# A change to a kernel

A Trainium2 kernel in raw Bass. Each change is traced through the code before it is run; then its result is given, and at the end why.

## The inputs

From the reference program:

~~~python
kernel_name = 'mk_recurrent_d1_jaxref_r4_062429'
_drawn_inputs = setup_inputs
def setup_inputs(seed: int=0):
    np.random.seed(seed)
    _w = jnp.asarray
    def _L0_attn_setup():
        import jax, jax.numpy as jnp
        import numpy as np
        DIM = 256
        NUM_HEADS = 16
        DIM_HEAD = DIM // NUM_HEADS
        NORM = DIM_HEAD ** (-0.5)
        key = jax.random.key(seed)
        k0, k1, k2, k3 = jax.random.split(key, 4)
        B, N = (2, 512)
        x = jax.random.normal(k0, (B, N, DIM), dtype=jnp.float32)
        Wq = jax.random.normal(k1, (NUM_HEADS, DIM_HEAD, DIM_HEAD), dtype=jnp.float32) * DIM_HEAD ** (-0.5)
        Wp = jax.random.normal(k2, (DIM, DIM), dtype=jnp.float32) * DIM ** (-0.5)
        bp = jax.random.normal(k3, (DIM,), dtype=jnp.float32) * 0.01
        return {'x': x, 'Wq': Wq, 'Wp': Wp, 'bp': bp}
    _L0_attn_in = _L0_attn_setup()
    def _L0_ffn_setup():
        import jax, jax.numpy as jnp
        import numpy as np
        import math
        BETA = 0.9
        THRESHOLD = 1.0
        NUM_STEPS = 5
        ALPHA = 2.0
        @jax.custom_vjp
        def spike_fn(u):
            return (u > 0).astype(u.dtype)
        def _spike_fwd(u):
            return (spike_fn(u), u)
        def _spike_bwd(u, g):
            s = jnp.pi / 2.0 * ALPHA * u
            return (g * (ALPHA / 2.0) / (1.0 + s * s),)
        spike_fn.defvjp(_spike_fwd, _spike_bwd)
        key = jax.random.key(seed)
        k1, k2, k3 = jax.random.split(key, 3)
        n_embd = 256
        x = jax.random.normal(k1, (4, 512, n_embd), dtype=jnp.float32)
        W_fc = jax.random.normal(k2, (4 * n_embd, n_embd), dtype=jnp.float32) / math.sqrt(n_embd)
        W_proj = jax.random.normal(k3, (n_embd, 4 * n_embd), dtype=jnp.float32) / math.sqrt(4 * n_embd)
        return {'x': x, 'W_fc': W_fc, 'W_proj': W_proj}
    _L0_ffn_in = _L0_ffn_setup()
    _d = {'L0_attn_x': _L0_attn_in['x'], 'L0_attn_Wq': _L0_attn_in['Wq'], 'L0_attn_Wp': _L0_attn_in['Wp'], 'L0_attn_bp': _L0_attn_in['bp'], 'L0_ffn_W_fc': _L0_ffn_in['W_fc'], 'L0_ffn_W_proj': _L0_ffn_in['W_proj']}
    _x0 = _d['L0_attn_x']
    _d['L0_attn_x'] = jax.random.normal(jax.random.fold_in(jax.random.key(seed), 1), (16, 1024, 256), dtype=_x0.dtype)
    del _x0
    return _d
def setup_inputs(seed=0):
    import zlib
    import numpy as np
    out = dict(_drawn_inputs(seed))
    spreads = {}
    factors = {'L0_attn_bp': 8.0}
    for name, (base, spread) in spreads.items():
        noise = np.random.default_rng([zlib.crc32(name.encode()), seed]).standard_normal(out[name].shape)
        drawn = base * np.exp(spread * noise) if base else spread * noise
        out[name] = jnp.asarray(drawn.astype(out[name].dtype))
    for name, factor in factors.items():
        out[name] = (out[name] * factor).astype(out[name].dtype)
    return out
~~~

## The kernel

This version passes the check below. Parts that the changes do not touch are left out, as marked.

~~~python
from contextlib import ExitStack
from concourse import mybir
FP32 = mybir.dt.float32
FP16 = mybir.dt.float16
BF16 = mybir.dt.bfloat16
INT32 = mybir.dt.int32
ALU = mybir.AluOpType
ACT = mybir.ActivationFunctionType
AX = mybir.AxisListType
B, N, D = 16, 1024, 256
H, DH = 16, 16
F = 4 * D
P = 128
TT = N // P
KD = D // P
KF = F // P
HALF = 512
NH = N // HALF
G = 4
NG = H // G
UNITS = NH * NG
STEPS = UNITS * TT
STRIP = P // G
# ... lines 24 to 29 stand in the diff
BASES = (0, 64)
ROWS = 64 + 49
LN_EPS = 1e-5
BETA, THRESHOLD, SPIKE_STEPS = 0.9, 1.0, 5
QS = 1024.0
SCORE_SCALE = 4.0 / (QS * QS)
TWO_CROW = 0x6C006C00
CROW = 4096.0
SHIFT = 15.5
R2MAX = 130.0
XS = 1024.0
WS = 4096.0
HS = 64.0
RS = 1024.0
WMAX = 15.0
W2MAX = 3.5
def spike_thresholds():
    import numpy as np
    def count(y):
        mem, spikes = np.float32(0), 0
        for _ in range(SPIKE_STEPS):
            reset = np.float32(mem - np.float32(THRESHOLD) > 0)
            mem = np.float32(np.float32(np.float32(BETA) * mem) + y) - reset * np.float32(THRESHOLD)
            spikes += int(mem - np.float32(THRESHOLD) > 0)
        return spikes
    found = []
    for k in range(1, SPIKE_STEPS + 1):
        low, high = 0, int(np.float32(64.0).view(np.int32))
        while high - low > 1:
            mid = (low + high) // 2
            low, high = (low, mid) if count(np.int32(mid).view(np.float32)) >= k else (mid, high)
        found.append(float(np.int32(high).view(np.float32)))
    return found
FC, Y, PROJ, XT, Q, C = "fc", "y", "proj", "xt", "q", "c"
# ... lines 64 to 74 stand in the diff
    return n % 3
# ... lines 76 to 82 stand in the diff
    second = [[(0, Y, 0), (0, FC, 8), (0, Y, 1)], [(-1, PROJ, 3), (0, Y, 1), (0, Y, 0)]]
    if first:
        early = [[(0, FC, k) for k in range(AHEAD, KF)], [None] + [(0, FC, k) for k in range(AHEAD, KF - 1)]]
        second = [[(0, Y, 0), (0, FC, 8), (0, Y, 1)], [(0, FC, 7), (0, Y, 1), (0, Y, 0)]]
    return [(early, [12] * len(early[0])), (second, [60, 48]),
# ... lines 88 to 97 stand in the diff
    slots, ends = [[] for _ in TURNS], {}
    begins = stretches(first, last)
    for n, (pair, lengths) in enumerate(streams(first, last)):
        if not pair[0]:
            continue
        starts = slot_starts(begins[n], begins[n + 1], lengths)
        pieces = []
        for rows, groups in enumerate(pair):
            at = 0
            for group in groups:
                if group is None:
                    at += 12
                    continue
                kind = group[1]
                for i in range(PIECES[kind]):
                    pieces.append((at, rows, group, i))
                    at += COLUMNS[kind]
        opened = {pair[1][0]}
        for at, rows, group, i in sorted(pieces):
            kind = group[1]
            slot = [index for start, index in starts if start <= at + 1e-6][-1]
            own = [other for other in pieces if other[2] == group]
            later = group in opened or any(other[0] < at - COLUMNS[kind] * i for other in own if other[1] != rows)
            if exact:
                if i == PIECES[kind] - 1 and later:
                    slots[slot].append(group + (None, 0, True, True))
            else:
                slots[slot].append(group + (rows, i, not later, later))
            if i == PIECES[kind] - 1 and later:
                ends[group] = slot + 0.99
        if last:
            continue
        whole = []
# ... lines 131 to 138 stand in the diff
                ends[(1, kind, k)] = slot + 0.98
    if exact:
        for pieces in slots:
            pieces.sort(key=lambda piece: piece[2] if piece[1] == Y else 0)
    ahead = [(0, FC, k) for k in range(AHEAD)] if first else []
    for group in ahead:
        ends[group] = -1.0 + 0.1 * group[2]
    return ahead, slots, ends
def placed(first, last, at):
    usual, own = stretches(False, False), stretches(first, last)
    n = max(n for n in range(4) if usual[n] <= at)
    return own[n] + (at - usual[n]) * (own[n + 1] - own[n]) / (usual[n + 1] - usual[n])
class Signals:
    def __init__(self, sem, way):
        self.x_in = sem(f"{way}_x_in")
        self.x_again = sem(f"{way}_x_again")
        self.out_done = sem(f"{way}_out_done")
        self.q_out = sem(f"{way}_q_out")
        self.c_out = sem(f"{way}_c_out")
        self.scored = sem(f"{way}_scored")
        self.pv_done = sem(f"{way}_pv_done")
        self.exp_done = sem(f"{way}_exp_done")
        self.xhi_set = sem(f"{way}_xhi_set")
        self.xnt_set = sem(f"{way}_xnt_set")
        self.y_set = sem(f"{way}_y_set")
        self.th_set = sem(f"{way}_th_set")
        self.stat_set = sem(f"{way}_stat_set")
        self.aggr_set = sem(f"{way}_aggr_set")
        self.xn_set = sem(f"{way}_xn_set")
        self.relu_set = sem(f"{way}_relu_set")
        self.hhi_set = sem(f"{way}_hhi_set")
        self.fc_taken = self.hhi_set if way == "bounded" else self.relu_set
        self.qhi_set = sem(f"{way}_qhi_set")
        self.qlo_set = sem(f"{way}_qlo_set")
        self.c_set = sem(f"{way}_c_set")
        self.min_set = sem(f"{way}_min_set")
        self.cnt_link = sem(f"{way}_cnt_link")
        self.gate_set = sem(f"{way}_gate_set")
        self.acct_set = sem(f"{way}_acct_set")
        self.recip_set = sem(f"{way}_recip_set")
        self.scaled_set = sem(f"{way}_scaled_set")
        self.split_set = sem(f"{way}_split_set")
        self.res_set = sem(f"{way}_res_set")
        self.s_set = sem(f"{way}_s_set")
        self.comb_link = sem(f"{way}_comb_link")
        self.comb_set = sem(f"{way}_comb_set")
        self.veps_set = sem(f"{way}_veps_set")
        self.rstd_set = sem(f"{way}_rstd_set")
        self.rsq_set = sem(f"{way}_rsq_set")
        self.h_set = sem(f"{way}_h_set")
        self.sq_set = sem(f"{way}_sq_set")
# ... lines 190 to 198 left out
def build(nc, x, wq_t, wq_e, wp_s, bp, wfc_t, wfc_rows, wproj_t, consts, q_scratch, c_scratch, q_own_scratch,
# ... lines 200 to 204 left out
    with ctx:
# ... lines 206 to 210 left out
        w_proj = sb("w_proj", [P, KF, D], FP32)
# ... lines 212 to 243 left out
        h_t = sb("h_t", [P, KF, HALF], FP32)
# ... lines 245 to 268 left out
        proj_stage = res[:, :, :, :].rearrange("p a b n -> p (a b n)").rearrange("p (k f) -> p k f", k=KF)
# ... lines 270 to 290 left out
        def emptied(s, kind, b, k):
            return {FC: (s.fc_taken, b * 16 + (k + 1)), Y: (s.y_set, b * 4 + (k + 1)), PROJ: (s.s_set, b * 4 + (k + 1)),
                    XT: (s.xnt_set, b * 4 + (k + 1)), Q: (s.qlo_set, b * 4 + (k + 1)), C: (s.c_set, b * 2 + (k + 1))}[kind]
        def stack_parts(odd, at):
            parts, base = q_scratch.rearrange("(i w) s e n -> w s e i n", w=2)[odd], BASES[odd]
            return [(stack[base + row:base + row + DH, at, :], parts[part, :, at, :])
                    for stack, order in ((key_stack, (0, 0, 1)), (query_stack, (0, 1, 0))) for row, part in zip((0, 16, 33), order)]
        block = ctx.enter_context(nc.Block())
        def batches(eng, body):
            body(0, 0, True, False)
            with nc.Fori(1, B - LAP, LAP, engines=(eng.engine,), hint_back_edge=True) as b:
                for n in range(LAP):
                    body(b + n, (1 + n) % 2, False, False)
            body(B - 1, (B - 1) % 2, False, True)
        def in_general(eng, run):
            eng.wait_ge(bounded.out_done, B * 32 + 16)
# ... lines 307 to 311 left out
        def _(sp):
# ... lines 313 to 325 left out
            def run(s, exact):
                stack_loads = 16 * (4 if exact else 14)
                def load_x(b):
                    wait_apart(sp, s.pe_done[XT], b * 4)
                    wait_apart(sp, s.vones_set, b * 4)
                    sp.dma_start(x_tok[:, :, :], x_v[b, :, :, :]).then_inc(s.x_in, 16)
                def store_q(b):
# ... lines 333 to 340 left out
                    for part, q in enumerate((q_hi, q_lo)):
# ... lines 342 to 346 left out
                def load_stack(b, g, odds=(0, 1)):
# ... lines 348 to 361 left out
                    for odd, base in enumerate(BASES):
# ... lines 363 to 370 left out
                def place_max(b):
# ... lines 372 to 375 left out
                    for half in range(NH):
                        for odd, base in enumerate(BASES):
# ... lines 378 to 380 left out
                def load_checks():
                    sp.wait_ge(s.pe_done[XT], B * 4)
                    sp.wait_ge(s.vones_set, B * 4)
# ... lines 384 to 401 left out
                def body(b, parity, first, last):
                    if exact:
                        place_max(b)
                    elif last:
                        load_checks()
                    if not last and not first:
# ... lines 408 to 411 left out
                    if last:
# ... lines 413 to 424 left out
                for part in range(2):
                    sp.wait_ge(s.comb_set, (B - 1) * 4 + 3 + part)
                    sp.dma_start(out_v[B - 1, :, 4 + 2 * part:6 + 2 * part, :], x_out[:, 2 * part:2 * part + 2, :]).then_inc(s.out_done, 16)
                sp.wait_ge(s.out_done, B * 32 + 16)
# ... lines 429 to 431 left out
        def _(pe):
            def run(s, exact):
                def product(out, a, b, first=True, last=True):
                    for n, (x, y) in enumerate(TERMS):
                        ins = nc.tensor.matmul(out, a(x), b(y), start=first and n == 0, stop=last and n == 2)
                    return ins
                def half_piece(b, parity, kind, k, rows, i, begins, ends, bank):
                    here = slice(64 * rows, 64 * rows + 64)
                    x, y = TERMS[i % 3]
                    if kind == FC:
                        half, f, part = k // KF, k % KF, i // 3
# ... lines 443 to 446 left out
                    if kind == Y:
                        t, f = i // 24, i // 3 % KF
# ... lines 449 to 454 left out
                    if begins and i == 0:
                        pe.wait_ge(s.res_set, b * 8 + (4 * half + 4))
# ... lines 457 to 459 left out
                def tail_pair(k, pair):
                    for t in range(2):
                        col = (2 * k + t) % 4 * P
                        ins = product(aux[BANK[PROJ][k]][:, t * D:(t + 1) * D], lambda x: res16[:, x, 1, pair, col:col + P],
                                      lambda x: w_p16[:, x, pair, :], pair == 0 and t == 0, pair == 1 and t == 1)
                    return ins
                def half_ready(b, kind, k):
                    return s.half_done[kind], b * COUNT[kind] + (k + 1 - (AHEAD if kind == FC else 0))
                def whole_group(b, parity, kind, k, bank):
                    half = k // KF if kind == FC else k // 2
                    cols = slice(half * HALF, (half + 1) * HALF)
                    if kind == FC:
                        f = k % KF
# ... lines 473 to 479 left out
                    elif kind == Y:
                        for t in range(2):
                            col = (2 * k + t) % 4 * P
                            for f in range(KF):
                                if t == 0:
                                    pe.wait_ge(s.h_set, b * 16 + (8 * half + f + 1))
                                ins = nc.tensor.matmul(bank[:, t * D:(t + 1) * D], h_t[:, f, col:col + P], w_proj[:, f, :],
                                                       start=f == 0, stop=f == KF - 1)
                    elif kind == PROJ:
                        pe.wait_ge(s.res_set, b * 8 + (4 * half + 4))
# ... lines 490 to 498 left out
                    elif kind == XT:
# ... lines 500 to 504 left out
                    elif kind == Q:
# ... lines 506 to 517 left out
                def sums(b, at, upto):
                    while at < upto:
                        step, low = at // 2, at % 2
                        high = 2 if at // 2 == (at + 1) // 2 and at + 1 < upto else low + 1
                        unit, j = step // TT, step % TT
                        half, g = unit // NG, unit % NG
                        if j == 0 and low == 0:
                            wait(pe, s.acct_set, b * 8 + unit)
# ... lines 526 to 560 left out
                def score_tile(b, tile):
                    unit, j = tile // (2 * TT), tile // 2 % TT
                    half, g = unit // NG, unit % NG
# ... lines 564 to 573 left out
                for n, (kind, k) in enumerate(prep_groups(exact)):
# ... lines 575 to 591 left out
                def body(b, parity, first, last):
                    ahead, slots, _ = plan(first, last, exact)
# ... lines 594 to 596 left out
                    if first:
                        holder = {bank: (0,) + group for bank, group in held.items()}
                    elif exact:
                        holder = {0: (-1, PROJ, 1), 1: (-1, Y, 2), 2: (-1, Y, 3)}
                    else:
                        holder = {0: (0, FC, 0), 1: (-1, Y, 2), 2: (-1, Y, 3)}
                    def bank_free(group):
                        offset, kind, k = group
                        bank = bank_of(kind, k, first and offset == 0)
                        before, of, which = holder[bank]
                        pe.wait_ge(*emptied(s, of, b + before, which))
                        holder[bank] = group
                        return aux[bank]
                    def side(piece):
                        offset, kind, k, rows, i, begins, ends = piece
                        if begins and i == 0:
                            if first and not exact and (kind, k) == (Y, 0):
                                pe.wait_ge(proj_split, 2)
                            if first and not exact and (kind, k) == (PROJ, 0):
                                pe.wait_ge(wp_split, 2)
                            bank_free(piece[:3])
                        bank = aux[bank_of(kind, k, first and offset == 0)]
                        if rows is None:
                            whole_group(b + offset, (parity + offset) % 2, kind, k, bank)
                            return
                        if ends and i == 0:
                            pe.wait_ge(*half_ready(b + offset, kind, k))
                        ins = half_piece(b + offset, (parity + offset) % 2, kind, k, rows, i, begins, ends, bank)
                        if ends and i == PIECES[kind] - 1:
                            ins.then_inc(s.pe_done[kind], 1)
                        if begins and i == PIECES[kind] - 1:
                            ins.then_inc(s.half_done[kind], 1)
                    if first and not exact:
                        pe.wait_ge(fc_split, 2)
                    for group in ahead:
                        bank = bank_free(group)
                        whole_group(b, parity, group[1], group[2], bank)
                    if first and not exact:
                        pe.wait_ge(wp_split, 3)
                    for (at, length), pieces in zip(TURNS, slots):
                        if at >= LAG:
                            sums(b, at - LAG, at - LAG + length)
                        elif not first:
                            sums(b - 1, 2 * STEPS + at - LAG, 2 * STEPS + at - LAG + length)
                        score_tile(b, at)
                        score_tile(b, at + 1)
                        early = len(pieces) if length == 3 else len(pieces) * 3 // 5
                        for piece in pieces[:early]:
                            side(piece)
                        score_tile(b, at + 2)
                        for piece in pieces[early:]:
                            side(piece)
                        if length == 4:
                            score_tile(b, at + 3)
                        if last and not exact and at == TURNS[-3][0]:
                            for (kind, k), free in zip(TAIL, ((s.y_set, B * 4), (s.s_set, (B - 1) * 4 + 2))):
                                pe.wait_ge(*free)
                                pe.wait_ge(s.res_set, b * 8 + 6)
                                tail_pair(k, 0)
                batches(pe, body)
                sums(B - 1, 2 * STEPS - LAG, 2 * STEPS)
                for (kind, k), free in zip(TAIL, ((s.y_set, B * 4), (s.s_set, (B - 1) * 4 + 2))):
                    if exact:
                        pe.wait_ge(*free)
                        whole_group(B - 1, (B - 1) % 2, kind, k, aux[BANK[kind][k]])
                    else:
                        pe.wait_ge(s.res_set, B * 8)
                        tail_pair(k, 1).then_inc(s.pe_done[PROJ], 1)
            run(bounded, False)
            in_general(pe, run)
        @block.scalar
        def _(act):
            def run(s, exact):
                def x_hi(k, bank):
                    chunk, half = k % 2, k // 2
                    act.wait_ge(s.pe_done[XT], k + 1)
                    nc.scalar.activation(xn_t16[0][:, 0, chunk, half * HALF:(half + 1) * HALF], bank[:, :], ACT.Copy,
                                         scale=XS).then_inc(s.xhi_set, 1)
                def tanh(b, k):
                    act.wait_ge(s.cnt_link, b * 20 + (k + 1) * 5)
                    nc.scalar.activation(y_sb[:, k % 2, :], cnt[:, k, :], ACT.Tanh, scale=0.5 / SPIKE_STEPS).then_inc(s.th_set, 1)
                if not exact:
                    act.wait_ge(wq_in, H * 16)
                    nc.scalar.activation(w_q16[:, 0, :, :], w_q[:, :, :], ACT.Copy, scale=WS).then_inc(wq_split, 1)
                if not exact:
                    for k in range(4):
                        x_hi(k, aux[prep_bank(k)])
                if not exact:
                    act.wait_ge(fc_staged, 16)
                    nc.scalar.activation(w_fc16[:, 0, :, :], fc_stage, ACT.Copy, scale=WS).then_inc(fc_split, 1)
                else:
                    act.wait_ge(folded, 2)
                    nc.scalar.activation(w_p[:, :, :], fold_bank, ACT.Copy).then_inc(fold_again, 1)
                def relu_ahead(k):
                    act.wait_ge(s.pe_done[FC], k + 1)
                    wait(act, s.h_set, k - 1)
                    nc.scalar.activation(r[:, k % 2, :], aux[bank_of(FC, k, True)][:, :], ACT.Relu, scale=HS ** 0.5 / (XS * WS)).then_inc(s.relu_set, 1)
                if not exact:
                    act.wait_ge(folded, 1)
                    nc.scalar.activation(w_p16[:, 0, :, :], fold_bank, ACT.Copy, scale=WS).then_inc(wp_split, 1)
                    act.wait_ge(s.q_out, 64)
                    for dst, src in stack_parts(1, slice(0, G // 2)):
                        act.dma_start(dst, src).then_inc(s.stack_in[0], 16)
                    for k in range(2):
                        relu_ahead(k)
# ... lines 702 to 710 stand in the diff
                            act.wait_ge(s.scored, b * 128 + (tile + 1))
                            wait(act, s.pv_done, b * 128 + (2 * ((tile - NE) // 2) + 2))
                            nc.scalar.activation(e[:, tile % NE, :, :], scores[tile % 2][:, :, :], ACT.Exp,
                                                 scale=4.0 if exact else SCORE_SCALE).then_inc(s.exp_done, 1)
                        for k, when in after:
                            if when == turn:
                                tanh(b - (k < 0), k % 4)
                batches(act, body)
                for k in range(2, 4):
                    tanh(B - 1, k)
            run(bounded, False)
            in_general(act, run)
        @block.vector
        def _(dve):
            nc.vector.memset(w_q[:, :, :], 0.0).then_inc(w_set, 1)
            nc.vector.memset(w_fold[:, :, :], 0.0).then_inc(w_set, 1)
            nc.vector.memset(minus_half[:, :], -0.5).then_inc(w_set, 1)
            nc.vector.memset(key_row[0], TWO_CROW).then_inc(key_row_set, 1)
            dve.wait_ge(const_in, 16)
            nc.vector.tensor_copy(head_sum[:, :, :], const[:, P:P + KD * H].rearrange("p (k h) -> p k h", k=KD)).then_inc(w_set, 1)
            nc.vector.memset(c_min[:, :], 0.0).then_inc(c_init, 1)
            nc.vector.memset(used[:, :], 0.0).then_inc(used_set, 1)
            def run(s, exact):
                def ln_stats(b, t):
                    if t == 0:
                        dve.wait_ge(s.x_in, b * 16 + 16)
                        wait(dve, s.xn_set, b * 8)
                    nc.vector.bn_stats(stats[:, t, :], x_tok[:, t, :]).then_inc(s.stat_set, 1)
                    if t == TT - 1:
                        wait_apart(dve, s.rstd_set, b)
                        wait_apart(dve, s.stat_set, b * 8 + 8)
                        for u in range(TT):
                            nc.vector.bn_aggr(mean_var[:, u, :], stats[:, u, :]).then_inc(s.aggr_set, 1)
                def ln_apply(b, t):
                    dve.wait_ge(s.rstd_set, b + 1)
                    nc.vector.tensor_scalar(x_tok[:, t, :], x_tok[:, t, :], mean_var[:, t, 0:1], rstd[:, t:t + 1],
                                            ALU.subtract, ALU.mult).then_inc(s.xn_set, 1)
                def q_split(b, k, bank):
                    chunk, half = k % 2, k // 2
                    cols = slice(half * HALF, (half + 1) * HALF)
                    dve.wait_ge(s.pe_done[Q], b * 4 + (k + 1))
                    if exact:
                        wait(dve, s.q_out, b * 32)
                        nc.vector.tensor_scalar(q_own[:, chunk, cols], bank[:, :], 1.0, None, ALU.mult).then_inc(s.qlo_set, 1)
                        return
                    wait(dve, s.q_out, b * 64)
                    wait(dve, s.sq_set, b * 4)
                    nc.vector.tensor_scalar(q_hi[:, chunk, cols], bank[:, :], QS / (XS * WS), None, ALU.mult).then_inc(s.qhi_set, 1)
                    dve.wait_ge(s.qhi_set, b * 4 + (k + 1))
                    nc.vector.scalar_tensor_tensor(q_lo[:, chunk, cols], bank[:, :], QS / (XS * WS), q_hi[:, chunk, cols],
                                                   ALU.mult, ALU.subtract).then_inc(s.qlo_set, 1)
                def c_rows(b, k, bank):
                    dve.wait_ge(s.pe_done[C], b * 2 + (k + 1))
# ... lines 764 to 772 left out
                def x_split(b, parity, k, bank):
                    chunk, half = k % 2, k // 2
                    cols = slice(half * HALF, (half + 1) * HALF)
                    wait(dve, s.pe_done[FC], (b - 1) * 16)
                    dve.wait_ge(s.pe_done[XT], b * 4 + (k + 1))
# ... lines 778 to 788 left out
                def y_out(b, k, bank):
                    wait(dve, s.gate_set, b * 4 + (k - 1))
                    dve.wait_ge(s.pe_done[Y], b * 4 + (2 * (k // 2) + 2))
                    nc.vector.tensor_scalar(y_sb[:, k % 2, :], bank[:, :], 1.0 if exact else 1.0 / (HS * WS), None, ALU.mult) \
                        .then_inc(s.y_set, 1)
# ... lines 794 to 802 left out
                def relu(b, k, bank, ahead):
                    if not ahead:
                        dve.wait_ge(s.pe_done[FC], b * 16 + (k + 1))
# ... lines 806 to 810 left out
                    wait(dve, s.pe_done[Y], b * 4 + (2 * (k // KF)))
                    dve.wait_ge(s.relu_set, b * 16 + (k + 1))
                    nc.vector.scalar_tensor_tensor(h_t16[:, 0, k % KF, :], bank[:, :], HS ** 0.5 / (XS * WS), r[:, k % 2, :],
                                                   ALU.mult, ALU.mult).then_inc(s.hhi_set, 1)
                def spikes(b, k, levels):
                    if levels[0] == 0:
                        dve.wait_ge(s.y_set, b * 4 + (k + 1))
# ... lines 818 to 825 left out
                def gate(b, k):
                    dve.wait_ge(s.th_set, b * 4 + (k + 1))
                    nc.vector.scalar_tensor_tensor(cnt[:, k, :], y_sb[:, k % 2, :], 1.0, cnt[:, k, :], ALU.add, ALU.mult).then_inc(s.gate_set, 1)
                def take_sums(b, unit):
                    wait(dve, s.scaled_set, b * 8 + unit)
                    if unit % 2 == 0:
                        wait(dve, s.res_set, b * 8 + unit)
                    dve.wait_ge(s.pv_done, b * 128 + (unit + 1) * 2 * TT)
                    nc.vector.transpose(acc_t[:, :, :].rearrange("p c r -> p (c r)"), acc[:, :]).then_inc(s.acct_set, 1)
                def normalise(b, unit):
                    own, sums = (slice(DH, STRIP), 0) if unit % 2 else (slice(0, DH), DH)
                    dve.wait_ge(s.acct_set, b * 8 + (unit + 1))
                    nc.vector.reciprocal(recip[:, :, :], acc_t[:, :, sums:sums + 1]).then_inc(s.recip_set, 1)
                    dve.wait_ge(s.recip_set, b * 8 + (unit + 1))
                    nc.vector.tensor_tensor(scaled_t[:, :, own], acc_t[:, :, own],
                                            recip[:, :, :].broadcast_to((P, HALF // STRIP, DH)), ALU.mult).then_inc(s.scaled_set, 1)
                def split_sums(b, pair):
                    wait(dve, s.pe_done[PROJ], (b - 1) * 4 + (2 * (pair // 2) + 2))
                    dve.wait_ge(s.scaled_set, b * 8 + (2 * pair + 2))
                    if exact:
                        nc.vector.transpose(res[:, pair // 2, pair % 2, :],
                                            scaled_t[:, :, :].rearrange("p c r -> p (c r)")).then_inc(s.res_set, 2)
# ... lines 848 to 852 left out
                def turn_sums(b, pair):
# ... lines 854 to 856 left out
                    for x in range(2):
                        nc.vector.transpose(res16[:, x, pair // 2, pair % 2, :],
                                            scaled_t16[:, x, :, :].rearrange("p c r -> p (c r)")).then_inc(s.res_set, 1)
                def add_bias(b, k, bank):
                    dve.wait_ge(s.pe_done[PROJ], b * 4 + (k + 1))
# ... lines 862 to 868 left out
                    ins.then_inc(s.s_set, 1)
                def combine(b, k):
                    dve.wait_ge(s.s_set, b * 4 + (k + 1))
# ... lines 872 to 889 left out
                def reduce_bounds():
# ... lines 891 to 901 left out
                    nc.vector.tensor_scalar(used[:, 3:4], used[:, 3:4], 1.0 / WMAX, None, ALU.mult).then_inc(used_set, 1)
                    dve.wait_ge(s.min_set, B * 2)
                    nc.vector.tensor_scalar(used[0:H, 4:5], c_min[:, 0:1], -CROW / (QS * QS * (R2MAX + SHIFT)), None, ALU.mult) \
                        .then_inc(used_set, 1)
                    dve.wait_ge(used_set, 11)
                    nc.vector.tensor_reduce(used_most[:, :], used[:, :], AX.X, ALU.max).then_inc(used_set, 1)
                def set_flag():
                    dve.wait_ge(flag_in, 16)
                    nc.vector.tensor_reduce(used_all[:, 0:1], used_all, AX.X, ALU.max).then_inc(flag_part, 1)
                    dve.wait_ge(flag_part, 1)
                    nc.vector.tensor_scalar(flag[:, :], used_all[:, 0:1], 1.0, None, ALU.is_gt).then_inc(flag_set, 1)
                if exact:
                    for base in BASES:
                        for stack in q_rows:
                            nc.vector.memset(stack[base:base + 33, :, :], 0.0).then_inc(cleared, 1)
                    nc.vector.memset(pick_max, 0.0).then_inc(cleared, 1)
                    dve.wait_ge(cleared, 5)
                    for base in BASES:
                        nc.vector.memset(pick_max[base + 32:base + 33, :], 1.0).then_inc(cleared, 1)
                for t in range(TT):
                    ln_stats(0, t)
                for t in range(TT):
                    ln_apply(0, t)
                if not exact:
                    dve.wait_ge(wq_split, 1)
                    nc.vector.scalar_tensor_tensor(w_q16[:, 1, :, :], w_q[:, :, :], WS, w_q16[:, 0, :, :],
                                                   ALU.mult, ALU.subtract).then_inc(wq_split, 1)
                for n, (kind, k) in enumerate(prep_groups(exact)):
                    bank = aux[prep_bank(n)]
                    if kind == XT and exact:
                        x_split(0, 0, k, bank)
                    if kind == XT and not exact:
                        x_lo(0, 0, k, bank)
                    if kind == Q:
                        q_split(0, k, bank)
                    if kind == C:
                        dve.wait_ge(c_init, 1)
                        c_rows(0, k, bank)
                if not exact:
                    split_lo(w_fc16, fc_stage, fc_split)
                def body(b, parity, first, last):
                    _, _, ends = plan(first, last, exact)
                    if exact:
                        row_maxima(b)
                    tasks = []
                    def usual(at):
                        return placed(first, last, at)
                    for (offset, kind, k), at in ends.items():
                        bank = aux[bank_of(kind, k, first and offset == 0)]
                        if kind == FC:
                            tasks.append((at, relu, (b, k, bank, first and not exact and k < 2)))
# ... lines 953 to 959 stand in the diff
                            tasks.append((at, q_split, (b + 1, k, bank)))
                        if kind == C:
                            tasks.append((at, c_rows, (b + 1, k, bank)))
                    if not first:
                        for k in range(2, 4):
# ... lines 965 to 976 stand in the diff
                    if not last:
                        (stats_at, stats_by), (apply_at, apply_by) = ((0.6, 0.3), (3.0, 0.3)) if first else ((4.4, 0.55), (9.3, 0.5))
                        for t in range(TT):
                            tasks.append((stats_at + stats_by * t, ln_stats, (b + 1, t)))
                            tasks.append((apply_at + apply_by * t, ln_apply, (b + 1, t)))
                    elif not exact:
                        tasks.append((usual(17.0), reduce_bounds, ()))
                        tasks.append((usual(24.0), set_flag, ()))
                    if first and not exact:
                        tasks.append((-0.85, split_fold, ()))
                        tasks.append((-0.65, split_lo, (w_proj16, proj_stage, proj_split)))
                    for unit in range(-1, UNITS - 1):
                        of, which = (b, unit) if unit >= 0 else (b - 1, UNITS - 1)
                        at = len(BLOCKS) * (unit + 1) + 1.4
                        if unit >= 0 or not first:
# ... lines 992 to 998 stand in the diff
                        task(*args)
                batches(dve, body)
                for k in range(2, 4):
                    gate(B - 1, k)
                take_sums(B - 1, UNITS - 1)
                normalise(B - 1, UNITS - 1)
                split_sums(B - 1, UNITS // 2 - 1)
                turn_sums(B - 1, UNITS // 2 - 1)
                for kind, k in TAIL:
                    add_bias(B - 1, k, aux[BANK[kind][k]])
                    combine(B - 1, k)
            run(bounded, False)
            in_general(dve, run)
        @block.gpsimd
        def _(pool):
            nc.gpsimd.memset(v_ones[:, :, :, :], 1.0).then_inc(v_set, 1)
            pool.wait_ge(v_set, 1)
            nc.gpsimd.memset(key_row[1], TWO_CROW).then_inc(v_set, 1)
            pool.wait_ge(v_set, 2)
            def run(s, exact):
                def inv_std(b):
                    wait(pool, s.xn_set, b * 8)
                    wait_apart(pool, s.aggr_set, b * 8 + 8)
                    nc.gpsimd.tensor_scalar(var_eps[:, :], mean_var[:, :, 1], LN_EPS, None, ALU.add).then_inc(s.veps_set, 1)
                    pool.wait_ge(s.veps_set, b + 1)
                    nc.gpsimd.tensor_tensor(rstd[:, :], var_eps[:, :], minus_half[:, :], ALU.pow).then_inc(s.rstd_set, 1)
                def square_q(b, k):
                    chunk, half = k % 2, k // 2
                    cols = slice(half * HALF, (half + 1) * HALF)
                    pool.wait_ge(s.qhi_set, b * 4 + (k + 1))
                    wait(pool, s.pe_done[C], b * 2)
                    nc.gpsimd.tensor_tensor(q_sq[:, chunk, cols], q_hi[:, chunk, cols], q_hi[:, chunk, cols], ALU.mult).then_inc(s.sq_set, 1)
                def place_v(b, g):
                    wait(pool, s.pv_done, (b - 1) * 128 + (NG + g + 1) * 2 * TT)
                    wait_apart(pool, s.xn_set, b * 8 + 8)
                    at = 16 * (g % 2)
                    nc.gpsimd.tensor_copy(v_ones[:, :, G * g:G * g + G, at:at + DH],
                                          x_tok[:, :, G * g * DH:(G * g + G) * DH].rearrange("p t (h e) -> p t h e", h=G)).then_inc(s.vones_set, 1)
                def square_h(b, k):
                    f = k % KF
                    pool.wait_ge(s.relu_set, b * 16 + (k + 1))
                    wait(pool, s.pe_done[Y], b * 4 + (2 * (k // KF)))
                    tile = r[:, k % 2, :]
                    if exact:
                        nc.gpsimd.tensor_tensor(h_t[:, f, :], tile, tile, ALU.mult).then_inc(s.h_set, 1)
                        return
                    wait(pool, s.h_set, b * 16 + k)
                    nc.gpsimd.tensor_tensor(r_squared[:, :], tile, tile, ALU.mult).then_inc(s.rsq_set, 1)
                    pool.wait_ge(s.hhi_set, b * 16 + (k + 1))
                    pool.wait_ge(s.rsq_set, b * 16 + (k + 1))
                    nc.gpsimd.tensor_tensor(h_t16[:, 1, f, :], r_squared[:, :], h_t16[:, 0, f, :], ALU.subtract).then_inc(s.h_set, 1)
                def square_weights():
                    pool.wait_ge(checks_in, 2 * 16)
                    pool.wait_ge(s.q_out, B * 64)
                    pool.wait_ge(s.sq_set, B * 4)
# ... lines 1054 to 1063 left out
                def body(b, parity, first, last):
                    _, _, ends = plan(first, last, exact)
                    tasks = []
                    for (offset, kind, k), at in ends.items():
                        if kind == FC:
                            tasks.append((at, square_h, (b, k)))
                        if kind == Q and not exact:
                            tasks.append((at, square_q, (b + 1, k)))
                    if not last:
                        tasks.append((2.8 if first else 8.6, inv_std, (b + 1,)))
                        tasks += [(len(BLOCKS) * (NG + g + 1) + 1.4, place_v, (b + 1, g)) for g in range(NG)]
                    elif not exact:
                        tasks.append((placed(first, last, 11.0), square_weights, ()))
                    for _, task, args in sorted(tasks, key=lambda task: task[0]):
# ... lines 1078 to 1081 left out
def kernel(L0_attn_x, L0_attn_Wq, L0_attn_Wp, L0_attn_bp, L0_ffn_W_fc, L0_ffn_W_proj):
# ... lines 1083 to 1093 left out
    arrays = {
# ... lines 1095 to 1097 left out
        "wproj_t": wproj.T.reshape(KF, P, D).transpose(1, 0, 2),
# ... lines 1099 to 1108 left out
    out = nc.dram_tensor("out", (B, N, D), FP32, kind="ExternalOutput").ap()
# ... lines 1110 to 1113 left out
~~~

## The check

Each version is built for the chip and then run in the instruction-level simulator with its race detector on. The run must end, and the outputs must be finite and agree with the reference within bounds. A version can fail by a data race, a semaphore race, a deadlock, NaN or inf, wrong values, a read of memory that it has not written, or a refusal by the build. The simulator fills memory that was never written with NaN and refuses most reads of bytes that still belong to an earlier tile.

## Change 1, to the kernel above

~~~diff
--- before.py
+++ after.py
@@ -24,6 +24,7 @@
 ROUND = 2
 LAG = 7
 BLOCKS = {0: 3, 3: 4, 7: 3, 10: 3, 13: 3}
+SHARE = [3, 4, 3, 3, 3]
 TURNS = [(2 * TT * unit + at, length) for unit in range(UNITS) for at, length in BLOCKS.items()]
 LAP = 2
 AHEAD = 4
@@ -64,11 +65,11 @@
 COUNT = {FC: KF * NH, Y: TT // 2, PROJ: TT // 2, XT: KD * NH, Q: KD * NH, C: NH}
 PREP = [(XT, k) for k in range(4)] + [(Q, k) for k in range(4)] + [(C, k) for k in range(2)]
 TAIL = [(PROJ, k) for k in range(2, 4)]
-BANK = {FC: [k % KF % 3 for k in range(16)], Y: [1, 2, 1, 2], PROJ: [2, 0, 2, 0], XT: [0, 0, 2, 0], Q: [1, 2, 0, 1], C: [2, 0]}
+BANK = {FC: [k % KF % 3 for k in range(16)], Y: [1, 2, 1, 2], PROJ: [2, 0, 2, 0], XT: [0, 0, 2, 0], Q: [0, 2, 2, 1], C: [1, 0]}
 TERMS = ((0, 0), (0, 1), (1, 0))
 PIECES = {FC: 6, Y: 48, PROJ: 12}
 COLUMNS = {FC: 2, Y: 1, PROJ: 1}
-PLAIN = [(XT, 2), (XT, 3), (Q, 0), (Q, 1), (Q, 2), (Q, 3), (C, 0), (C, 1)]
+PLAIN = [(XT, 2, 0, 0), (XT, 3, 1, 0), (Q, 0, 1, -1), (Q, 1, 3, 0), (Q, 2, 3, -1), (Q, 3, 5, 0), (C, 0, 5, -1), (C, 1, 7, 0)]
 def prep_groups(exact):
     return [group for group in PREP if not (exact and group[0] == C)]
 def prep_bank(n):
@@ -76,7 +77,7 @@
 def bank_of(kind, k, first):
     return (k + 2) % 3 if first and kind == FC and k < KF else BANK[kind][k]
 def stretches(first, last):
-    return (0, 4, 14, 29, 40) if first else (0, 9, 18, 27, 36) if last else (0, 9, 20, 30, 40)
+    return (0, 4, 16, 29, 40) if first else (0, 9, 18, 27, 36) if last else (0, 9, 18, 31, 40)
 def streams(first, last):
     early = [[(0, FC, k) for k in range(1, 8)] + [(-1, PROJ, 2), (-1, PROJ, 3)],
              [(0, FC, k) for k in range(8)] + [(-1, PROJ, 2)]]
@@ -88,10 +89,12 @@
             ([[(0, FC, k) for k in range(9, 16)] + [(0, PROJ, 0), (0, PROJ, 1)], [(0, FC, k) for k in range(8, 16)] + [(0, PROJ, 0)]], [12] * 9),
             ([[(0, Y, 2), None if last else (1, FC, 0), (0, Y, 3)], [(0, PROJ, 1), (0, Y, 3), (0, Y, 2)]], [60, 48])]
 def slot_starts(begin, end, lengths):
+    share = [SHARE[i % len(BLOCKS)] for i in range(begin, end)]
     at, slot, starts = 0, begin, []
     for n, length in enumerate(lengths):
         upto = max(slot + 1, begin + round((at + length) / sum(lengths) * (end - begin)))
-        starts += [(at + length * i / (upto - slot), slot + i) for i in range(upto - slot)]
+        own = share[slot - begin:upto - begin]
+        starts += [(at + length * sum(own[:i]) / sum(own), slot + i) for i in range(upto - slot)]
         at, slot = at + length, upto
     return starts
 def plan(first, last, exact):
@@ -131,8 +134,8 @@
         if n == 1:
             whole = [(XT, k, (6 if first else 11) + k) for k in range(2)]
         if n == 2:
-            at = [index for start, index in starts for half in range(9) if abs(start - 12 * half) < 1e-6]
-            whole = [(kind, k, at[half]) for half, (kind, k) in enumerate(PLAIN)]
+            at = [[index for start, index in starts if 12 * half - 1e-6 <= start < 12 * half + 12 - 1e-6] for half in range(9)]
+            whole = [(kind, k, at[half][which]) for kind, k, half, which in PLAIN]
         for kind, k, slot in whole:
             if not (exact and kind == C):
                 slots[slot].append((1, kind, k, None, 0, True, True))
@@ -702,9 +705,9 @@
                     act.wait_ge(proj_staged, 16)
                     nc.scalar.activation(w_proj16[:, 0, :, :], proj_stage, ACT.Copy, scale=WS).then_inc(proj_split, 1)
                 def body(b, parity, first, last):
-                    tasks = [(0, 27), (1, 33)]
+                    tasks = [(0, 30), (1, 35)]
                     if not first:
-                        tasks = [(-2, 4), (-1, 17)] + tasks
+                        tasks = [(-2, 4), (-1, 15)] + tasks
                     after = [(k, int(placed(first, last, turn))) for k, turn in tasks]
                     for turn, (at, length) in enumerate(TURNS):
                         for tile in range(at, at + length):
@@ -953,7 +956,7 @@
                         if kind == Y and (last or k < 2):
                             tasks.append((at + 0.001 * k, y_out, (b, k, bank)))
                         if kind == PROJ:
-                            tasks.append((at + 0.005, add_bias, (b + offset, k, bank)))
+                            tasks.append((usual(32.05) if offset == 0 and k == 1 else at + 0.005, add_bias, (b + offset, k, bank)))
                         if kind == XT:
                             tasks.append((at, x_split, (b + 1, 1 - parity, k, bank)))
                         if kind == Q:
@@ -965,12 +968,12 @@
                             tasks.append((0.001 * k, y_out, (b - 1, k, aux[BANK[Y][k]])))
                         tasks += [(usual(at), task, args) for at, task, args in (
                             (0.3, spikes, (b - 1, 2, (0, 1))), (3.3, spikes, (b - 1, 2, (2, 3, 4))), (5.6, gate, (b - 1, 2)),
-                            (14.6, spikes, (b - 1, 3, (0, 1))), (15.6, spikes, (b - 1, 3, (2, 3, 4))), (18.6, gate, (b - 1, 3)),
-                            (9.6, combine, (b - 1, 2)), (19.2, combine, (b - 1, 3)))]
+                            (13.3, spikes, (b - 1, 3, (0, 1))), (14.3, spikes, (b - 1, 3, (2, 3, 4))), (17.2, gate, (b - 1, 3)),
+                            (9.6, combine, (b - 1, 2)), (17.3, combine, (b - 1, 3)))]
                     tasks += [(usual(at), task, args) for at, task, args in (
-                        (25.3, spikes, (b, 0, (0, 1))), (26.6, spikes, (b, 0, (2, 3, 4))), (28.6, gate, (b, 0)),
-                        (31.9, spikes, (b, 1, (0, 1))), (32.6, spikes, (b, 1, (2, 3, 4))), (34.6, gate, (b, 1)),
-                        (30.4, combine, (b, 0)), (35.2, combine, (b, 1)))]
+                        (27.5, spikes, (b, 0, (0, 1))), (28.3, spikes, (b, 0, (2, 3, 4))), (31.7, gate, (b, 0)),
+                        (32.3, spikes, (b, 1, (0, 1))), (33.3, spikes, (b, 1, (2, 3, 4))), (36.7, gate, (b, 1)),
+                        (31.8, combine, (b, 0)), (36.8, combine, (b, 1)))]
                     if last:
                         for k in range(2, 4):
                             tasks.append((36.6 + (k - 2), spikes, (b, k, range(SPIKE_STEPS))))
@@ -992,7 +995,7 @@
                             tasks.append((at, take_sums, (of, which)))
                             tasks.append((at + 0.01, normalise, (of, which)))
                             if which % 2:
-                                wait_for = {-1: 1.1, 1: 0.8, 3: 3.0, 5: 0.6}[unit]
+                                wait_for = {-1: 1.1, 1: 0.8, 3: 3.9 if not last else 1.0, 5: 2.3}[unit]
                                 tasks.append((at + wait_for, split_sums, (of, which // 2)))
                                 tasks.append((at + wait_for + 0.01, turn_sums, (of, which // 2)))
                     for _, task, args in sorted(tasks, key=lambda task: task[0]):
~~~

### Trace

1. The diff, hunk by hunk.
- `SHARE = [3, 4, 3, 3, 3]` is a new Python list, one entry per turn of a unit.
- `BANK[Q]` becomes `[0, 2, 2, 1]` and `BANK[C]` becomes `[1, 0]`. `PLAIN` gains a half index and a position within that half.
- `stretches` moves: first `(0, 4, 16, 29, 40)`, usual `(0, 9, 18, 31, 40)`.
- `slot_starts` divides each length over its slots by `SHARE` instead of evenly.
- The placement of whole groups for `n == 2` follows the new `PLAIN`. The one for `n == 1` (XT 0 and 1) is unchanged.
- The tanh turns on ScalarE move.
- On VectorE, add_bias for PROJ 1 and the spikes, gate, combine and split_sums positions move.

2. `PLAIN` in the usual third stretch, 18 to 31, with 13 slots over nine lengths of 12. `begin + round(12(n+1)/108*13)` gives ends at 1, 3, 4, 6, 7, 9, 10, 12, 13. The halves therefore own slots 18; 19,20; 21; 22,23; 24; 25,26; 27; 28,29; 30. Then XT2 is at 18, XT3 at 19, Q0 at 20, Q1 at 22, Q2 at 23, Q3 at 25, C0 at 26 and C1 at 28.

3. Do the new banks collide with open FC groups? In half h, rows 0 opens FC(9+h) and rows 1 closes FC(8+h).
- Half 0 uses banks 1 and 0, and XT2 takes 2.
- Half 1 uses 2 and 1, and XT3 and Q0 take 0.
- Half 3 uses 1 and 0, and Q1 and Q2 take 2.
- Half 5 uses 0 and 2, and Q3 and C0 take 1.
- Half 7 uses PROJ0 in 2 and FC15 in 1, and C1 takes 0.

Each is the free bank, and `pe.wait_ge(*emptied(s, of, b + before, which))` covers each handover. For example, FC11 opens bank 0 at slot 21 and waits for q_split of Q0, which VectorE has at 20.98. This stretch is sound. In the first batch it starts at 16 with the same 13 slots.

4. add_bias for PROJ 1 at `usual(32.05)`. Could it come before PROJ1 ends?
- Usual batch: the fourth stretch is 31 to 40, with slots 31..35, shares 4,3,3,3,3, and slot 31 wide 15. PROJ1 ends at 31.99, which is before 32.05.
- Last batch: slot 27 covers 11.25 columns, so the piece at 11 is still inside it. The end is 27.99 and the task is at 28.05.
- First batch: slots 29..34, shares 3,3,4,3,3,3 (sum 19), first width 9.47. Pieces 10 and 11 fall in slot 30, so the end is 30.99, while the task is at 29 + 1.05*11/9 = 30.28.

In the first batch VectorE thus blocks early on `pe_done[PROJ]`. In slot 30 PROJ1's pieces come before Y3's piece at column 12, and Y3's bank 2 needs add_bias of PROJ0, at 28.995. No cycle appears there.

5. Spikes, tanh and gate. In the usual batch, spikes of k=0 finish from 28.3, tanh is at turn 30 and gate at 31.7. For k=1 the positions are 33.3, 35 and 36.7. For k=3 of the previous batch they are 14.3, 15 and 17.2. `y_out` of k=1 waits for `gate_set` b*4, and it sits at 17.991, behind the gate at 17.2. The order holds.

6. split_sums. Pair 1 is at 21.4 + 3.9 = 25.3 (22.4 in the last batch). PROJ0 opens at slot 28 usual, 26 first and 25 last, and take_sums of unit 4 at 26.4 waits for `res_set` b*8+4. Pair 2 is at 33.7, ahead of take_sums of unit 6 at 36.4 and of the tail wait at turn 37. All of these producers precede their waits.

7. Second stretch, where XT0 and XT1 are placed by the unchanged `whole = [(XT, k, (6 if first else 11) + k) for k in range(2)]`. Both use bank 0, as FC8 does (`8 % 8 % 3` = 0). In the first batch the stretch is 4 to 16 and the first length of 60 ends at 4 + round(6.67) = 11. The shares over slots 4..10 are 3,3,4,3,3,3,3, sum 22. Boundaries are 0, 8.2, 16.4, 27.3, 35.5, 43.6, 51.8. FC7 (bank `(7+2)%3` = 0) ends in slot 5, XT0 is in 6 and XT1 in 7, and FC8 at column 48 opens in slot 9. That is sound.

8. The same in a usual batch, 9 to 18. The length of 60 ends at 9 + round(5.0) = 14, so it covers slots 9..13. `SHARE[i % 5]` for 9, 10, 11, 12, 13 is 3, 3, 4, 3, 3, sum 16. The starts are 0, 11.25, 22.5, 37.5, 48.75. Rows 0 holds Y0 in columns 0..47, so FC8's first piece is at 48. Because 48 < 48.75, that piece falls in slot 12, while the piece at 50 falls in slot 13. XT1 is at 11 + 1 = slot 12 as well. Under the old code the stretch 9 to 20 had six even slots of width 10, which put column 48 in slot 13, after XT1.

9. Order inside slot 12. The pair pieces are appended first, by `slots[slot].append(group + (rows, i, not later, later))`, and whole groups come after, by `slots[slot].append((1, kind, k, None, 0, True, True))`. TensorE therefore meets FC8's piece 0 first. FC8 has only rows 0 here, so `later` is false and `begins` true. `bank_free` waits for XT0 to be emptied and sets `holder[0] = (0, FC, 8)`. XT1 then calls `bank_free`, finds FC8 as the holder, and waits for `s.fc_taken` ≥ b*16 + 9, which in the bounded run is `hhi_set`.

10. Who raises `hhi_set` to that value? Only VectorE's `relu(b, 8, ...)`, behind `dve.wait_ge(s.pe_done[FC], b * 16 + (k + 1))`. The ninth FC increment comes from the closing rows 1 of FC8, in half 0 of the third stretch (slot 18). That lies after XT1 in TensorE's own stream. FC8's remaining opening pieces in slot 13 are also behind it. TensorE waits on VectorE, which waits on TensorE. The Trainium skill's tensor-engine page has matmuls start and complete in program order, and the pull-ahead covers only weight loads, so nothing gets around the wait.

11. Weighing. Batch 0 runs through its own layout. The loop starting at b = 1 uses the usual layout and stops at slot 12, whatever the timing. Bank conflicts are not reached, because the wait precedes XT1's write. The early add_bias of step 4 closes. The forecast is a hang in the second batch.

Verdict before the run: it deadlocks (chance of passing: 4 in 100).

### Result

The version deadlocked.

~~~text
DeadlockException: Deadlock detected!
simulate(): machine quiescent with 8 timeline(s) still parked — deadlock:
  Core 0: DVE waits for PE, PE waits for DVE.
  The program has branches, so an instruction said to be still to come may never run.
  Core 0: DVE is stuck at I-20847 (TensorScalarPtr, kernel.py:784): bounded_pe_xt (Sem177) is 9 and must be >= 10. PE I-3182 (Matmult, kernel.py:506) adds 1 on each pass of its loop, and PE is stuck in that loop at I-3244; 7 more instructions would add to it.
  Core 0: PE is stuck at I-3244 (EventSemaphore, just before kernel.py:506): bounded_hhi_set (Sem141) is 24 and must be >= 25. DVE I-20629 (TensorScalarPtr, kernel.py:816) adds 1 on each pass of its loop, and DVE is stuck in that loop at I-20847; 47 more instructions would add to it.
  Core 0: PL is stuck at I-25274 (RegisterAlu, just before kernel.py:1049): bounded_relu_set (Sem140) is 24 and must be >= 25. DVE I-20624 (TensorScalarPtr, kernel.py:810) adds 1 on each pass of its loop, and DVE is stuck in that loop at I-20847; 47 more instructions would add to it.
  Core 0: ACT is stuck at I-16550 (EventSemaphore, just before kernel.py:716): bounded_scored (Sem130) is 169 and must be >= 170. PE I-2582 (Matmult, kernel.py:559) adds 1 on each pass of its loop, and PE is stuck in that loop at I-3244; 383 more instructions would add to it.
  ... the rest is left out
~~~

## Trying a fix

Steps 8 to 10 found it. PE lacks `bounded_hhi_set` 25 (24 stands): XT1 waits for FC8, opened earlier in slot 12. DVE lacks `bounded_pe_xt` 10 (9 stands): x_split of XT1 precedes relu 8. A repair must put XT1 in a slot before FC8.

~~~diff
--- before.py
+++ after.py
@@ -133,5 +133,5 @@
         whole = []
         if n == 1:
-            whole = [(XT, k, (6 if first else 11) + k) for k in range(2)]
+            whole = [(XT, k, (6 if first else 10) + k) for k in range(2)]
         if n == 2:
             at = [[index for start, index in starts if 12 * half - 1e-6 <= start < 12 * half + 12 - 1e-6] for half in range(9)]
~~~

XT0 in slot 10 follows PROJ3, which closes in slot 9 with add_bias at 9.995; XT1 is in slot 11, and its x_split at 11.98 precedes FC8 in slot 12. The new risk is order on VectorE: x_split of XT0 moves to 10.98, behind ln_apply of tile 3 at 10.8 but ahead of tile 4. A left-out XT wait beyond the first four tiles would hang; likely it asks for four. Chance of passing: 85 in 100.

The patched version passed the check.

The run confirms the order: XT0 and XT1 reach TensorE before FC8 opens bank 0, and no later fault of the change shows. It also bears out the forecast's guess at left-out lines, in so far as XT0 asks for no more than the first four tiles. The one-line patch cures the fault and keeps the whole change. It moves XT0 and XT1 one slot earlier in the usual batches. The try's "must" was too strict: queuing XT1 ahead of FC8's first piece within slot 12, or moving that piece to slot 13, would break the same cycle; neither was run. The `10` stays hard-coded like the `6`. The patched version was not run on a chip.

## Why change 1 failed

A wait must not need, directly or through another engine's queue, an increment that stands later in its own queue; the rule comes from the code and the message. The Trainium skill's TensorE page keeps matmuls in program order, so a chip would hang too.

The original kernel had the same `11`, but six even slots of width 10 put column 48 in slot 13, behind XT1 in slot 12. Nothing in the code tied that number to the slot widths.

The trace in hindsight. Steps 8 to 10 decided it and hold: the column 48 against 48.75, the append order, and the wait for `fc_taken` ≥ b*16 + 9. Step 11's second batch is confirmed: a count of 16 + 8 means that every FC group of batch 0 was taken and TensorE was in batch 1. The deadlock came in slot 12 of batch 1, so that result alone settled nothing about the later stretches in usual batches or about the last batch. The patched version ran through them and passed.

To carry over. When a change resizes the slots of a schedule, recompute which slot each piece falls in beside any slot number left hard-coded, and check that two groups sharing a PSUM bank still reach the engine's queue in the order their handover waits need.
